# A change to a kernel

A Trainium2 kernel in raw Bass. Each change is traced through the code before it is run; then its result is given, and at the end why.

## The inputs

From the reference program:

~~~python
kernel_name = 'mk_sandwich_d1_jaxref_r8_e87f48'
~~~

The reference program's inputs, by name, type and shape:

~~~text
L0_attn_hidden_states: float32 [1, 2048, 256]
L0_attn_Wqkv_w: float32 [4096, 256]
L0_attn_Wqkv_b: float32 [4096]
L0_attn_lambda_q1: float32 [128]
L0_attn_lambda_k1: float32 [128]
L0_attn_lambda_q2: float32 [128]
L0_attn_lambda_k2: float32 [128]
L0_attn_subln_w: float32 [256]
L0_attn_out_w: float32 [256, 2048]
L0_attn_out_b: float32 [256]
L0_ffn_SU_ug: float32 [256]
L0_ffn_SU_dp: float32 [1024]
L0_ffn_Wscale_ug: float32 [2048]
L0_ffn_Wscale_dp: float32 [256]
L0_ffn_W_up: float32 [1024, 256]
L0_ffn_W_gate: float32 [1024, 256]
L0_ffn_W_down: float32 [256, 1024]
~~~

## The kernel

This version passes the check below. Parts that the changes do not touch are left out, as marked.

~~~python
import math
from collections import deque
from contextlib import ExitStack
from dataclasses import dataclass
import concourse.bass as bass
from concourse import mybir
F32 = mybir.dt.float32
F32R = mybir.dt.float32r
F16 = mybir.dt.float16
ALU = mybir.AluOpType
ACT = mybir.ActivationFunctionType
X = mybir.AxisListType.X
P = 128
SEQ = 2048
HID = 256
D = 128
NQH = 16
NKH = 8
GROUPS = NKH // 2
INTER = 1024
JT = INTER // 128
TILES = SEQ // P
CT = HID // P
LAMBDA_INIT = 0.8 - 0.6 * math.exp(-0.3 * 1)
SCALE = float(D) ** -0.5
EPS = 1e-5
BANK = 512
QB = BANK // P
DUOS = TILES
ALL_DUOS = GROUPS * DUOS
CHUNKS = 5
NS = 4
WORK_BANKS = 8 - NS
E1_ROOM = 10 * BANK
E2_ROOM = 7 * BANK
PT_ROOM = 6 * BANK
TURNS = 8
HALF_MAX = 32768.0
O_UNIT = 2048.0
X_UNIT = 8.0
MASKED = -1e30
LOWEST = -3e38
HIGHEST = 3e38
K_CHUNKS = SEQ // BANK
V_UNITS = TILES // 2
K_COL = NQH
SUBLN_COL = K_COL + NKH
WS_COL = SUBLN_COL + CT
SU_COL = WS_COL + 2 * JT
SUD_COL = SU_COL + CT
COLS = SUD_COL + JT
PAIR_ORDER = (3, 7, 4, 2, 5, 1, 6, 0)
LAST_ORDER = (0, 7, 1, 6, 2, 5, 3, 4)
FIRST_HALF = 3
QUERY_AT = 3
LATE_FIRST = False
GATED_EARLY = 8
FIRST_STEPS = (
# ... lines 59 to 67 left out
WITH_GATED = {
# ... lines 69 to 77 left out
AHEAD = {}
BY_VECTOR = ()
QUEUE_LAGS = {"Z": 1}
SCALAR_LAGS = {}
VECTOR_LAGS = {"Z": 1, "F": 1, "FH": 1, "U": 1}
FFN_CHUNKS = SEQ // BANK
def chunk_tiles(c):
    return (2 * c, 2 * c + 1, TILES - 2 - 2 * c, TILES - 1 - 2 * c)
def pair_of(u):
    return (LAST_ORDER if u // (DUOS // 2) == GROUPS - 1 else PAIR_ORDER)[u % (DUOS // 2)]
def chunk_blocks(i):
    n = i + 1
    k = -(-n // QB)
    return [n // k + (c < n % k) for c in range(k)]
def first_key(i, c):
    return P * sum(chunk_blocks(i)[:c])
def duo_chunks(d):
    out = []
    e = 2 * pair_of(d // 2) + d % 2
    for n, (i, s) in enumerate(sorted(((TILES - 1 - e, 0), (e, 1)))):
        blocks = chunk_blocks(i)
        for c, b in enumerate(blocks):
            out.append((2 * d + n, s, i, c, b * P, c + 1 == len(blocks)))
    assert len(out) == CHUNKS
    return out
LAG = {"ACT": 0.17, "DVE": 0.14, "POOL": 0.1, "SP": 0.0}
SCORE_US, VALUE_US = 0.00129, 0.00257
@dataclass
class Op:
# ... lines 107 to 112 left out
    lag: float = 0.0
def ring(widths, room, restart=None):
    at, placed, live, blockers = 0, [], [], []
    for q, w in enumerate(widths):
        if q == restart:
            at = room // 2
        if at + w > room:
            at = 0
        blockers.append([x for x, a, b in live if a < at + w and at < b])
        live = [(x, a, b) for x, a, b in live if not (a < at + w and at < b)] + [(q, at, at + w)]
        placed.append(at)
        at += w
    return placed, blockers
def chunk_widths():
    return [c[4] for d in range(ALL_DUOS) for c in duo_chunks(d)]
def score_use(d, m, j):
    return CHUNKS * (2 * d + m) + j
def plan():
# ... lines 131 to 134 left out
    steps, orders, done = [], {e: [] for e in ("ACT", "DVE", "POOL", "SP")}, set()
# ... lines 136 to 141 left out
    def duo_of(q):
        return divmod(q, CHUNKS)
    def add(line, engine, kind, what, us, after, rank, lag=0.0):
        waiting.setdefault((engine, line), deque()).append(
            (count[0], Op(engine, kind, what, us, tuple(after), rank, lag)))
        count[0] += 1
    def spawn(kind, what):
        pe = ("PE", kind, what)
        if kind == "S":
            d, m, j = what
            o, s, i, c, w, last = duo_chunks(d)[j]
            q = CHUNKS * d + j
            unit = [] if d % DUOS else [("DVE", "CU", d // DUOS)]
            add("S", "DVE", "S", what, (0.17 if last else 0.07) + 0.00104 * w + (0.25 if last and c else 0), [pe] + unit, 0)
            if last:
                own = [jj for jj, ch in enumerate(duo_chunks(d)) if ch[0] == o]
                for jj in own:
                    qq, ww = CHUNKS * d + jj, duo_chunks(d)[jj][4]
                    room = [("DVE", "SPLIT", duo_of(x)) for x in e1_blockers[qq]] if m == 0 else \
                        [("SP", "SPLIT", duo_of(x)) for x in e2_blockers[qq]]
                    add("E", "ACT", "E", (d, m, jj), 0.23 + 0.00084 * ww, [("DVE", "S", what)] + room, 1)
                if m == 1:
                    add("I", "DVE", "SUMS", o, 0.1, [("ACT", "E", (d, 1, own[-1]))], 0)
                    add("I", "DVE", "INV", o, 0.08, [("DVE", "SUMS", o)], 0)
                    add("I", "POOL", "GAIN", o, 0.56, [("DVE", "INV", o)] + ([] if o else [("DVE", "LAM2", None)]), 0)
                    for jj in own:
                        qq, ww = CHUNKS * d + jj, duo_chunks(d)[jj][4]
                        room = [("PE", "PV", duo_of(x)) for x in pt_blockers[qq]]
                        add("A", "ACT", "E2", (d, jj), 0.19 + 0.00083 * ww, [("POOL", "GAIN", o)], 3)
                        add("M", "POOL", "MIX", (d, jj), 0.19 + 0.00212 * ww, [("POOL", "GAIN", o)], 2)
                        add("H", "ACT", "SPLIT", (d, jj), 0.19 + 0.00083 * ww, [("POOL", "MIX", (d, jj))], 2)
                        add("L", "DVE", "SPLIT", (d, jj), 0.13 + 0.00104 * ww, [("ACT", "SPLIT", (d, jj))], 2)
                        add("T", "SP", "SPLIT", (d, jj), 0.3 + 0.002 * ww, [("DVE", "SPLIT", (d, jj))] + room, 0, 2.2)
        elif kind == "PV":
            o, last = duo_chunks(what[0])[what[1]][0], duo_chunks(what[0])[what[1]][5]
            if last:
                add("P", "ACT", "SQ", o, 0.37, [pe] + ([("DVE", "VE", o - 4)] if o >= 4 else []), 0)
                add("N", "DVE", "VE", o, 0.13, [("ACT", "SQ", o)], 0)
                add("N", "POOL", "OT", o, 0.55, [("DVE", "VE", o)] + ([("DVE", "OL", o - 4)] if o >= 4 else []), 0)
                add("R", "ACT", "OH", o, 0.37, [("POOL", "OT", o)] + ([("SP", "OX", o - 4)] if o >= 4 else []), 0)
                add("R", "DVE", "OL", o, 0.4, [("ACT", "OH", o)], 0)
                add("X", "SP", "OX", o, 1.2, [("DVE", "OL", o)] + ([("PE", "OP", o - 4)] if o >= 4 else []), 0, 2.2)
        elif kind == "OP":
            add("Q", "DVE", "OP", what, 0.4, [pe], 1)
            if what % (2 * DUOS) >= 2 * DUOS - 2 and what // (2 * DUOS) + 1 < GROUPS:
                steps_of("WO", (what // (2 * DUOS) + 1, next(ch[1] for ch in duo_chunks(what // 2) if ch[0] == what)))
            tile = next(ch[2] for ch in duo_chunks(what // 2) if ch[0] == what)
            add("D", "SP", "OP", what, 0.1, [("DVE", "OP", what)], 1)
        elif kind == "QP":
            add("Q", "ACT", "QP", what, 0.37, [pe], 0)
            add("Q", "DVE", "QP", what, 0.4, [("ACT", "QP", what)], 1)
        elif kind == "K":
            add("K", "ACT", "K", what, 0.58, [pe], 0)
# ... lines 195 to 213 left out
        elif kind in ("WQ", "WK", "WV"):
# ... lines 215 to 246 left out
                need = [("DVE", "OP", last_visit[chunk_tiles(c)[x]]) for x in (2 * half, 2 * half + 1)] if part == 0 \
# ... lines 248 to 286 left out
    def steps_of(kind, what):
        steps.append((kind, what))
        spawn(kind, what)
    def output_users(what):
        g, s = what
        if g == 0:
            return []
        return [o for o in range(2 * DUOS * g - 2, 2 * DUOS * g)
                if next(ch[1] for ch in duo_chunks(o // 2) if ch[0] == o) == s]
# ... lines 296 to 328 left out
                [x for c in range(2) for x in norm_steps(c, (0, 1, "add", 2, 3))]
# ... lines 330 to 365 left out
            return [("SP", "OX", what), ("DVE", "WO", (what // (2 * DUOS), tile_part(what)))]
# ... lines 367 to 384 left out
        if kind in ("G", "U"):
# ... lines 386 to 389 left out
        if kind in ("N", "DB") and what[0:1] == (2,) if kind == "N" else kind == "DB":
            return [("DVE", "OP", 2 * ALL_DUOS - 9)]
        return []
    def tile_part(o):
        return next(ch[1] for ch in duo_chunks(o // 2) if ch[0] == o)
    def pe_us(kind, what):
        if kind == "S":
            return SCORE_US * duo_chunks(what[0])[what[1 + 1]][4] + 0.01
        if kind == "PV":
            return VALUE_US * duo_chunks(what[0])[what[1]][4] + 0.02
        if kind == "IDLE":
            return 0.11 * what
        return {"OP": 0.66, "OV": 0.12, "QP": 0.67, "K": 1.32, "V": 1.33, "X": 0.44, "Z": 0.45, "F": 0.47, "G": 1.41,
                "U": 1.41, "CV": 0.24}.get(kind, 0.0)
    def bank_use(kind, what):
        return ("PV", duo_chunks(what[0])[what[1]][0]) if kind == "PV" else (kind, what)
    def may_start(kind, what):
        if any(x not in done for x in needs(kind, what)):
            return False
        use = bank_use(kind, what)
        if kind in evicted and use not in bank_of:
            last = min(latest, key=lambda x: x[0])[1]
            if last is not None and (*evicted[last[0]].split(), last[1]) not in done:
                return False
        return True
    def start_pe():
        for stream in (outputs, scores, norms, folds, products, gated) if LATE_FIRST else \
                (scores, outputs, norms, folds, products, gated):
            while stream and pe_us(*stream[0]) == 0.0 and may_start(*stream[0]):
                steps_of(*stream.popleft())
            if stream and may_start(*stream[0]) and pe_us(*stream[0]) > 0.0:
                kind, what = stream.popleft()
                use = bank_use(kind, what)
                if kind in evicted:
                    if use not in bank_of:
                        bank_of[use] = min(range(len(latest)), key=lambda b: latest[b][0])
                    held = kind == "PV" and not duo_chunks(what[0])[what[1]][5]
                    latest[bank_of[use]] = (10 ** 6 if held else len(steps), use)
                steps_of(kind, what)
                us = pe_us(kind, what)
                free_at["PE"] = now[0] + us
                busy["PE"] += us
                ending.append((now[0] + us + 0.12, count[0], ("PE", kind, what)))
                ending.append((now[0] + us, count[0] + 0.5, None))
                count[0] += 1
                return True
        return False
    def start(engine):
# ... lines 438 to 445 left out
        _, _, op = min(heads, key=lambda x: x[:2])
        line = next(line for (e, _), line in waiting.items() if e == engine and line and line[0][1] is op)
        line.popleft()
        orders[engine].append((op.kind, op.what))
# ... lines 450 to 474 left out
        done.update(name for at, _, name in ending if at <= now[0] + 1e-9 and name)
# ... lines 476 to 480 left out
def norm_steps(c, parts):
    return [("NA", (c, half)) if part == "add" else ("N", (c, part, half)) for part in parts for half in range(2)]
# ... lines 483 to 502 left out
def with_lags(steps, lags):
    placed = []
    for n, (kind, what) in enumerate(steps):
        lag = lags.get(kind, 0)
        placed.append((n + lag + (0.25 if lag else 0), (kind, what)))
    return [step for _, step in sorted(placed, key=lambda p: p[0])]
def placer(nc, first, end=229344):
    at = [first]
    def place(name, shape, dt=F32):
        size = 2 if dt is F16 else 4
        for n in shape[1:]:
            size *= n
        made = nc.alloc_sbuf_tensor_at(name, shape, dt, offset=at[0])
        at[0] += -(-size // 32) * 32
        assert at[0] <= end, (name, at[0])
        return made
    place.at = lambda: at[0]
    return place
def build(nc, hidden, w_qkv, w_o, cols, rows, lams, w_ug, w_d, out):
    x_tiles = hidden[0].rearrange("(t p) c -> p t c", p=P)
    out_tiles = out[0].rearrange("(t p) c -> p t c", p=P)
    steps, orders, _, _ = plan()
# ... lines 525 to 530 left out
    with ExitStack() as whole:
        def semaphores(stack, *names):
            return [stack.enter_context(nc.semaphore(n)) for n in names]
        whole.enter_context(nc.allow_non_contiguous_dma(reason="short columns of biases and scales"))
        S = [whole.enter_context(nc.psum_tensor(f"score_bank{b}", [P, BANK], F32)) for b in range(NS)]
        T = [whole.enter_context(nc.psum_tensor(f"turn_bank{b}", [P, BANK], F32)) for b in range(2)]
        O = whole.enter_context(nc.psum_tensor("sum_bank", [P, BANK], F32))
        R = whole.enter_context(nc.psum_tensor("proj_bank", [P, BANK], F32))
# ... lines 539 to 547 left out
        with ExitStack() as att:
# ... lines 549 to 637 left out
            def raw_w(f):
                return w_raw[:, f % 2, :].rearrange("p (ct n) -> p ct n", ct=CT)
# ... lines 640 to 642 left out
            def wug(f, co):
                return ((k_hi[:, co, 3 * BANK:], k_hi[:, co, 2 * BANK:3 * BANK]),
                        (spare[:, 12 + co, :], spare[:, 14 + co, :]),
                        (wq_lo[:, co, :], w2_lo[:, co, :]),
                        (spare[:, 10 + co, :], w3_lo[:, co, :]))[f]
# ... lines 648 to 668 left out
            def in_halves(jt, c):
                return jt >= 6 or (c % 2 == 1 and jt < 2)
            def h_source(c, jt, ap):
                return ap.rearrange("p (a n) -> p a n", a=2) if in_halves(jt, c) else ap
            def h_tile(c, jt, lo, tt):
                ap = h_of(c, jt)[lo]
                if in_halves(jt, c):
                    return ap[:, tt // 2, tt % 2 * P:(tt % 2 + 1) * P]
                return ap[:, tt * P:(tt + 1) * P]
# ... lines 678 to 700 left out
            (rows_landed, lam_landed, cols_landed, w_landed, ident_base, ident_ready, mask_ready, stat_step,
             stats_ready, rstd_step, rstd_ready, xn_act, xn_dve, lam_dots, lam_exps, lam_step, lam_ready, b_ready, w_hi, w_lo,
             s_full, s_act, s_dve, t_full, t_hi, t_lo, r_full, r_hi, r_free, kv_full, kv_act, kv_dve, v_lo,
             neg_ready, raw_ready, sums_ready, ratio_step, ratio_ready, gain_ready, e2_scaled, e2_act, p_pool, p_hi, p_lo, pv_done, o_hi, o_lo,
             msq_ready, rms_step, rms_ready) = semaphores(
                att, "rows_landed", "lam_landed", "cols_landed", "w_landed", "ident_base", "ident_ready", "mask_ready",
                "stat_step", "stats_ready", "rstd_step", "rstd_ready", "xn_act", "xn_dve", "lam_dots", "lam_exps", "lam_step",
# ... lines 708 to 711 left out
            (had_step, had_ready, scales_ready, folded_ready, wt_hi_ready, wt_lo_ready, xr_landed, n_step, n_scaled, n_added, n_pool,
             y_rstd, z_rstd, z_ready, wsd_landed, wd_landed, wd_pool, wd_dve, g_full, u_full, g_act, h_ready,
             h_hi_ready, h_lo_ready, d_full, d_half_ready, d_sum_ready, d_stats, d_aggr, d_var, d_centred, d_rstd, d_final) = semaphores(
# ... lines 715 to 717 left out
                "d_sum_ready", "d_stats", "d_aggr", "d_var", "d_centred", "d_rstd", "d_final")
            ones_ready, sqq_ready, unit_step, unit_ready, sq_ready, bound_full, bound_read, bound_step, scale_ready, bv_ready, eps_step, eps_ready = semaphores(
                att, "ones_ready", "sqq_ready", "unit_step", "unit_ready", "sq_ready", "bound_full", "bound_read", "bound_step", "scale_ready", "bv_ready",
                "eps_step", "eps_ready")
            oq_ready, o_full, o_read, o_step, so_ready, subln_ready = semaphores(
                att, "oq_ready", "o_full", "o_read", "o_step", "so_ready", "subln_ready")
            turned_o = semaphores(att, *[f"turned_o{n}" for n in range(4)])
# ... lines 725 to 740 left out
                if kind in ("WQ", "WK", "WV", "WO"):
                    w_use[kind, what] = len(w_use)
                if kind == "OP":
                    tile = next(ch[2] for ch in duo_chunks(what // 2) if ch[0] == what)
                    first_visit[what] = tile not in seen
                    seen.add(tile)
                    last_visit[tile] = what
                    if first_visit[what]:
                        last_first_visit = what
            neg_use = {}
            for d in range(ALL_DUOS):
                for m in range(2):
                    for o, _, _, c, _, last in duo_chunks(d):
                        if last and c > 0:
                            neg_use[o, m] = len(neg_use)
            scaled_by_act = {x: n for n, x in enumerate([x for k, x in orders["ACT"] if k == "E2"])}
            scaled_by_pool = {x: n for n, x in enumerate([x for k, x in orders["POOL"] if k == "E2"])}
            WORK = (T[0], T[1], R, O)
            latest = [(-4, None), (-3, None), (-2, None), (-1, None)][:WORK_BANKS]
# ... lines 760 to 771 left out
            def bank_for(*use):
                return WORK[bank_of[use]]
            def wait_turned(eng, q):
                eng.wait_ge(turned[q % TURNS], 16 * (q // TURNS + 1))
            def e1_of(q, w):
                return e1_all[:, e1_places[q]:e1_places[q] + w]
            def e2_of(q, w):
                return e2_all[:, e2_places[q]:e2_places[q] + w]
            def halves_of(q, w):
                at = 2 * e2_places[q]
                return p16[:, at:at + w], p16[:, at + w:at + 2 * w], p16[:, at:at + 2 * w]
            def tile_of(o):
                return next(ch[1:3] for ch in duo_chunks(o // 2) if ch[0] == o)
# ... lines 785 to 789 left out
            def q_cols(i):
                return (i % 2) * P
            def first_q_token(u, s):
                first = 2 * pair_of(u)
                return (TILES - 2 - first) * P if s == 0 else first * P
            block = att.enter_context(nc.Block())
            @block.sync
            def _(sp):
# ... lines 798 to 808 left out
                def load_input(c):
                    a, b = chunk_tiles(c)[0], chunk_tiles(c)[2]
                    sp.dma_start(z[:, 0:2, :], x_tiles[:, a:a + 2, :]).then_inc(xr_landed, 16)
                    sp.dma_start(z[:, 2:4, :], x_tiles[:, b:b + 2, :]).then_inc(xr_landed, 16)
                outputs_split = {g: 0 for g in range(GROUPS)}
                for kind, what in orders["SP"] + with_lags(tail, QUEUE_LAGS):
                    if kind == "SPLIT":
# ... lines 816 to 818 left out
                        if q >= TURNS or pt_blockers[q]:
                            sp.wait_ge(pv_done, max([q - TURNS, *pt_blockers[q]]) + 1)
                        at = 2 * pt_places[q]
                        sp.dma_start_transpose(p16T[:, at:at + 2 * w].rearrange("p (b n) -> p b n", n=P),
# ... lines 823 to 825 left out
                    elif kind == "OX":
                        o = what
                        sp.wait_ge(o_lo, o + 1)
                        if o >= 4:
                            sp.wait_ge(r_full, r_use["OP", o - 4] + 1)
                        sp.dma_start_transpose(oT16[:, o % 4, :].rearrange("p (b n) -> p b n", n=P), o16[:, o % 4, :])\
                          .then_inc(turned_o[o % 4], 16)
                    elif kind == "WV":
                        sp.wait_ge(w_lo, max(w_use[x, what] for x in ("WQ", "WK", "WV") if (x, what) in w_use) + 1)
                        if ("WQ", what) in w_use:
                            sp.wait_ge(w_lo, w_use["WQ", what] + 1)
                        sp.dma_start(w_raw[:, 0, :], w_o[what]).then_inc(w_landed, 16)
                    elif kind == "WO":
                        g = what[0]
                        outputs_split[g] += 1
                        if outputs_split[g] == 2:
                            sp.wait_ge(w_lo, max(w_use["WO", (g, s)] for s in range(2)) + 1)
                            if g + 1 < GROUPS:
                                sp.dma_start(w_raw[:, :, :], w_qkv[g + 1]).then_inc(w_landed, 16)
# ... lines 845 to 847 left out
                    elif kind == "OP" and what == last_first_visit:
                        sp.wait_ge(r_free, r_use["OP", last_first_visit] + 1)
                        sp.dma_start(wsd_row[:, :], rows[GROUPS + 1:GROUPS + 2, :].broadcast_to([P, HID]))\
                          .then_inc(wsd_landed, 16)
# ... lines 852 to 870 left out
            def _(pe):
                def free_bank(*use):
                    last = before[use]
                    if last and last[0] == "CV":
                        pe.wait_ge(bound_read, last[1] + 1)
                    elif last and last[0] == "OV":
                        pe.wait_ge(o_read, last[1] + 1)
                    elif last and last[0] in ("Z", "F", "X"):
                        pe.wait_ge(t_lo, t_use[last] + 1)
                    elif last and last[0] in ("QP", "OP"):
                        pe.wait_ge(r_free, r_use[last] + 1)
                    elif last and last[0] in ("K", "V"):
                        pe.wait_ge(kv_dve, kv_use[last] + 1)
                    elif last and last[0] == "DN":
                        pe.wait_ge(d_sum_ready, last[1] + 1)
                    elif last:
                        pe.wait_ge(o_lo, last[1] + 1)
                    return bank_for(*use)
                def score_bank(k):
                    if k >= NS:
                        pe.wait_ge(s_act, k - NS + 1)
                        pe.wait_ge(s_dve, k - NS + 1)
                    return S[k % NS]
                pe.wait_ge(ident_ready, 1)
                for kind, what in steps:
                    if kind == "IDLE":
                        for n in range(what):
# ... lines 898 to 907 left out
                    elif kind == "S":
# ... lines 909 to 926 left out
                        if d % 2 == 0:
                            pe.wait_ge(r_free, r_use["QP", (d // 2, s, m)] + 1)
                        pe.matmul(bank[:, 0:w], ql, kh, start=False, stop=True).then_inc(s_full, 1)
                    elif kind == "CV":
                        pe.wait_ge(sq_ready, 5 * what + 5)
# ... lines 932 to 935 left out
                        pe.matmul(bank[:, 0:3], ones[:, :], w_sq[:, :], start=True, stop=False)
                        pe.matmul(bank[:, 0:3], ones[:, :], wb_sq[:, :], start=False, stop=True).then_inc(bound_full, 1)
                    elif kind == "PV":
                        d, j = what
# ... lines 940 to 945 left out
                        for b in range(w // P):
# ... lines 947 to 951 left out
                            mm = pe.matmul(bank[:, 0:HID], lo, v16[:, kt, 0, :], start=False, stop=(kt == i))
                        mm.then_inc(pv_done, 1)
                    elif kind == "K":
                        g, m, c = what
# ... lines 956 to 1079 left out
            def _(act):
                def exponential(d, m, j):
# ... lines 1082 to 1088 left out
                    if m == 0 and e1_blockers[q]:
                        act.wait_ge(p_lo, max(e1_blockers[q]) + 1)
                    if m == 1:
                        for x in e2_blockers[q]:
# ... lines 1093 to 1095 left out
                    act.activation(e, S[k % NS][:, 0:w], ACT.Exp, bias=negmx[:, d % 2, m, s:s + 1],
                                   scale=-1.0 if alone else unit[:, g], accum_out=ssum[:, d % 4, s, m, c:c + 1]).then_inc(s_act, 1)
                act.dma_start(x_in[:, 2:4, :], x_tiles[:, 2:4, :]).then_inc(x_landed[0], 16)
                act.dma_start(x_in[:, 6:8, :], x_tiles[:, 6:8, :]).then_inc(x_landed[1], 16)
                act.dma_start(w_raw[:, :, 0:BANK], w_qkv[0][:, :, 0:BANK]).then_inc(w_landed, 16)
                act.dma_start(x_in[:, 12:16, :], x_tiles[:, 12:16, :]).then_inc(x_landed[3], 16)
                for kind, what in orders["ACT"] + with_lags(tail, SCALAR_LAGS):
                    if kind == "E":
                        exponential(*what)
                    elif kind == "E2":
# ... lines 1106 to 1108 left out
                        act.wait_ge(ratio_ready, o + 1)
                        act.activation(e, e, ACT.Copy, scale=ratio[:, d % 4, s:s + 1]).then_inc(e2_act, 1)
                    elif kind == "SPLIT":
                        d, j = what
                        o, s, _, _, w, _ = duo_chunks(d)[j]
                        q = CHUNKS * d + j
                        act.wait_ge(gain_ready, o + 1)
                        act.wait_ge(p_pool, q + 1)
                        act.activation(halves_of(q, w)[0], e1_of(q, w), ACT.Copy,
                                       scale=gain[:, d % 4, s:s + 1]).then_inc(p_hi, 1)
                    elif kind == "SQ":
                        o = what
                        act.wait_ge(pv_done, max(CHUNKS * (o // 2) + j for j, ch in enumerate(duo_chunks(o // 2))
                                                 if ch[0] == o) + 1)
                        if o >= 4:
                            act.wait_ge(rms_step, o - 3)
                        act.activation(o_half[:, o % 2, :], bank_for("PV", o)[:, 0:HID], ACT.Square,
                                       scale=float(2 * D) ** -0.5 / O_UNIT, accum_out=msq[:, o % 4:o % 4 + 1])\
                           .then_inc(msq_ready, 1)
                    elif kind == "OH":
                        o = what
                        act.wait_ge(rms_ready, o + 1)
                        if o >= 4:
                            act.wait_ge(turned_o[o % 4], 16 * (o // 4))
                        act.activation(o16[:, o % 4, 0:HID], bank_for("PV", o)[:, 0:HID], ACT.Copy,
                                       scale=rms[:, o % 4:o % 4 + 1]).then_inc(o_hi, 1)
                    elif kind == "OQ":
                        act.wait_ge(w_landed, 16 * (2 * what + 2))
                        if what == 0:
                            act.wait_ge(subln_ready, 1)
                        for n in range(2 * CT):
                            if n >= 2:
                                act.wait_ge(oq_ready, 4 * what + n - 1)
                            act.activation(o_sum[:, n % 2, :], w_raw[:, 0, n * HID:(n + 1) * HID], ACT.Square,
                                           scale=subln_s[:, n % CT:n % CT + 1], accum_out=o_sq[:, what, n:n + 1])\
                               .then_inc(oq_ready, 1)
                    elif kind == "QP":
                        u, s, m = what
                        act.wait_ge(r_full, r_use[kind, what] + 1)
                        head = u // (DUOS // 2) * 4 + 2 * s + m
                        if u % (DUOS // 2) == 0:
# ... lines 1150 to 1166 left out
                    elif kind == "NX":
                        act.wait_ge(rstd_ready, what + 1)
                        for t in range(4 * what, 4 * what + 2):
                            act.activation(x_in[:, t, :], x_in[:, t, :], ACT.Identity, bias=shift[:, t:t + 1],
                                           scale=rstd[:, t:t + 1]).then_inc(xn_act, 1)
                    elif kind == "X":
                        q, ct = divmod(what, CT)
                        act.wait_ge(t_full, t_use[kind, what] + 1)
                        act.activation(x16[:, 0, ct, q * BANK:(q + 1) * BANK], bank_for(kind, what)[:, :], ACT.Copy,
                                       scale=X_UNIT).then_inc(t_hi, 1)
                    elif kind == "CQ":
                        act.wait_ge(w_landed, 16 * (2 * what + 1))
# ... lines 1179 to 1183 left out
                    elif kind == "WQ":
                        act.wait_ge(scale_ready, 2 * what + 2)
                        if what > 0:
                            act.wait_ge(r_full, r_use["QP", (DUOS // 2 * what - 1, 1, 1)] + 1)
                        act.activation(wq16[:, 0, :, :], w_raw[:, :, 0:BANK], ACT.Copy,
                                       scale=w_scale[:, 0:1]).then_inc(w_hi, 1)
                    elif kind == "WK":
                        act.wait_ge(scale_ready, 2 * what + 2)
                        if what > 0:
                            act.wait_ge(kv_full, kv_use["V", (what - 1, V_UNITS - 1)] + 1)
                        act.activation(wkv16[:, 0, :, 0:HID], w_raw[:, :, BANK:BANK + HID], ACT.Copy,
                                       scale=w_scale[:, 1:2]).then_inc(w_hi, 1)
                    elif kind == "WV":
                        act.wait_ge(scale_ready, 2 * what + 2)
                        act.activation(wkv16[:, 0, :, HID:2 * HID], w_raw[:, :, BANK + HID:2 * BANK], ACT.Copy,
                                       scale=w_scale[:, 2:3]).then_inc(w_hi, 1)
                    elif kind == "WO":
                        g, s = what
                        act.wait_ge(so_ready, g + 1)
                        if g > 0:
                            act.wait_ge(r_full, max(r_use["OP", o] for o in range(2 * DUOS * g - 2, 2 * DUOS * g)
                                                    if tile_of(o)[0] == s) + 1)
                        for et in range(CT):
# ... lines 1207 to 1290 left out
            def _(dve):
                def d_product(n):
                    return d_sum[:, n % 2, :] if n < TILES - 1 else bank_for("DN", n)[:, 0:HID]
                def finish(n):
                    x, tile = n % 2, chunk_tiles(n // QB)[n % QB]
                    dve.wait_ge(d_centred, n + 1)
                    dve.wait_ge(d_rstd, n + 1)
                    if n >= 4:
                        dve.wait_ge(stored[n % 4], 16 * (n // 4))
                    dve.scalar_tensor_tensor(out=d_out[:, n % 4, 0:HID], in0=d_sum[:, x, :], scalar=d_rs[:, x:x + 1],
                                             in1=acc[:, tile, :], op0=ALU.mult, op1=ALU.add).then_inc(d_final, 1)
                for kind, what in orders["DVE"] + with_lags(tail, VECTOR_LAGS):
                    if kind == "S":
# ... lines 1304 to 1325 left out
                        if last and c > 0:
                            dve.wait_ge(s_dve, k + 1)
                            dve.tensor_reduce(neg_raw[:, d % 2, m, s:s + 1], mx[:, d % 2, m, s, 0:c + 1], X,
                                              ALU.max, negate=True).then_inc(raw_ready, 1)
                            dve.wait_ge(raw_ready, neg_use[o, m] + 1)
                            dve.tensor_tensor(negmx[:, d % 2, m, s:s + 1], neg_raw[:, d % 2, m, s:s + 1], unit[:, g],
# ... lines 1332 to 1366 left out
                    elif kind == "CU":
# ... lines 1368 to 1371 left out
                        dve.wait_ge(unit_step, 2 * what + 1)
                        dve.reciprocal(both[:, 1:2], both[:, 0:1]).then_inc(unit_step, 1)
                        dve.wait_ge(unit_step, 2 * what + 2)
                        dve.tensor_scalar(unit[:, g], both[:, 1:2], SCALE, None, ALU.mult).then_inc(unit_ready, 1)
                        dve.tensor_scalar(neg_unit[:, g], both[:, 1:2], -SCALE, None, ALU.mult).then_inc(unit_ready, 1)
                    elif kind == "OL":
                        o = what
                        dve.wait_ge(o_hi, o + 1)
                        dve.scalar_tensor_tensor(out=o16[:, o % 4, HID:2 * HID], in0=bank_for("PV", o)[:, 0:HID],
                                                 scalar=rms[:, o % 4:o % 4 + 1], in1=o16[:, o % 4, 0:HID],
                                                 op0=ALU.mult, op1=ALU.subtract).then_inc(o_lo, 1)
                    elif kind == "OS":
                        dve.wait_ge(o_full, what + 1)
                        if what > 0:
                            dve.wait_ge(so_ready, what)
                        dve.tensor_reduce(o_bound[:, 0:1], bank_for("OV", what)[:, 0:4], X, ALU.add).then_inc(o_read, 1)
                    elif kind == "QP":
                        u, s, m = what
                        dve.wait_ge(r_hi, n_qp[what] + 1)
                        head = u // (DUOS // 2) * 4 + 2 * s + m
                        dve.scalar_tensor_tensor(out=q16[:, u % 2, s, m, 1, :], in0=bank_for(kind, what)[:, 0:HID],
                                                 scalar=col[:, head:head + 1], in1=q16[:, u % 2, s, m, 0, :],
                                                 op0=ALU.add, op1=ALU.subtract).then_inc(r_free, 1)
                    elif kind == "K":
                        g, m, c = what
# ... lines 1397 to 1417 left out
                        dve.wait_ge(kv_act, kv_use["V", what] + 1)
                        dve.tensor_tensor(v16[:, 2 * v:2 * v + 2, 1, :],
                                          v_sum[:, n_v[what] % 2, :].rearrange("p (t n) -> p t n", t=2),
                                          v16[:, 2 * v:2 * v + 2, 0, :], ALU.subtract)\
                           .then_inc(v_lo, 1)
                    elif kind == "OP":
                        o, u = what, r_use[kind, what]
                        _, i = tile_of(o)
                        dve.wait_ge(r_full, u + 1)
                        if o % (2 * DUOS) == 0:
                            dve.wait_ge(so_ready, o // (2 * DUOS) + 1)
                        dve.wait_ge(r_free, u)
                        so_far = out_b_row[:, :] if first_visit[o] else acc[:, i, :]
                        dve.scalar_tensor_tensor(out=acc[:, i, :], in0=bank_for(kind, o)[:, 0:HID],
                                                 scalar=out_unit[:, o // (2 * DUOS):o // (2 * DUOS) + 1], in1=so_far,
                                                 op0=ALU.mult, op1=ALU.add).then_inc(r_free, 1)
                    elif kind == "LN":
                        dve.wait_ge(x_landed[what], 32 if what < 2 else 16)
                        for t in range(4 * what, 4 * what + 4):
                            dve.bn_stats(stats[:, t, :], x_in[:, t, :]).then_inc(stat_step, 1)
                        dve.wait_ge(stat_step, 4 * what + 4)
                        for t in range(4 * what, 4 * what + 4):
                            dve.bn_aggr(mv[:, t, :], stats[:, t, :]).then_inc(stats_ready, 1)
                    elif kind == "X":
# ... lines 1442 to 1452 left out
                    elif kind in ("WQ", "WK", "WV"):
# ... lines 1454 to 1460 left out
                        if kind == "WQ" and what == 0:
                            dve.tensor_scalar(subln_s[:, :], col[:, SUBLN_COL:SUBLN_COL + CT], 1.0 - LAMBDA_INIT,
                                              None, ALU.mult).then_inc(subln_ready, 1)
                    elif kind == "WO":
                        g, s = what
# ... lines 1466 to 1480 left out
                    elif kind == "LAM2":
# ... lines 1482 to 1488 left out
                        dve.scalar_tensor_tensor(out=lam_abs[:, 0:1], in0=neg_lam[:, :], scalar=-1.0, in1=neg_lam[:, :],
                                                 op0=ALU.mult, op1=ALU.max).then_inc(lam_step, 1)
                        dve.wait_ge(lam_step, 3)
                        dve.tensor_scalar(lam_abs[:, 1:2], lam_abs[:, 0:1], 1.0, None, ALU.add).then_inc(lam_step, 1)
                        dve.wait_ge(lam_step, 4)
                        dve.reciprocal(lam_abs[:, 2:3], lam_abs[:, 1:2]).then_inc(lam_step, 1)
# ... lines 1495 to 1528 left out
                    elif kind == "N" and what[1] % 2 == 0:
# ... lines 1530 to 1532 left out
                        if part == 0:
                            dve.wait_ge(r_free, max(r_use["OP", last_visit[t]] for _, t in pair) + 1)
                            if c > 0:
                                dve.wait_ge(z_rstd, c)
# ... lines 1537 to 1562 left out
                    elif kind == "DN":
# ... lines 1564 to 1575 left out
                        dve.bn_aggr(d_mv[:, x, :], d_st[:, x, :]).then_inc(d_aggr, 1)
                        dve.wait_ge(d_aggr, what + 1)
                        dve.tensor_scalar(d_ve[:, x:x + 1], d_mv[:, x, 1:2], EPS, None, ALU.add).then_inc(d_var, 1)
                        dve.tensor_scalar(d_sum[:, x, :], d_product(what), d_mv[:, x, 0:1], None,
                                          ALU.subtract).then_inc(d_centred, 1)
                        if what >= 1:
                            finish(what - 1)
                    elif kind == "DEND":
                        finish(TILES - 1)
                    elif kind == "VE":
                        o = what
                        c, g = slice(o % 4, o % 4 + 1), o // (2 * DUOS)
                        dve.wait_ge(msq_ready, o + 1)
                        if o % (2 * DUOS) == 0:
                            dve.wait_ge(eps_ready, g + 1)
                        if o >= 4:
                            dve.wait_ge(rms_ready, o - 3)
                        dve.tensor_scalar(rms_b[:, c], msq[:, c], eps_v[:, g:g + 1], None, ALU.add).then_inc(rms_step, 1)
                    elif kind == "SUMS":
                        o = what
                        d, chunks = o // 2, [ch for ch in duo_chunks(o // 2) if ch[0] == o]
                        s, nch = chunks[0][1], len(chunks)
                        last_j = max(j for j, ch in enumerate(duo_chunks(d)) if ch[0] == o)
                        dve.wait_ge(s_act, s_use(d, 1, last_j) + 1)
                        if o >= 8:
                            dve.wait_ge(ratio_ready, o - 7)
                            dve.wait_ge(gain_ready, o - 7)
# ... lines 1603 to 1609 left out
            def _(pool):
                def mix(d, j):
                    o, s, _, _, w, _ = duo_chunks(d)[j]
                    q = CHUNKS * d + j
                    a, b = e1_of(q, w), e2_of(q, w)
                    if (d, j) in scaled_by_act:
                        pool.wait_ge(e2_act, scaled_by_act[d, j] + 1)
                    else:
                        pool.wait_ge(e2_scaled, scaled_by_pool[d, j] + 1)
                    pool.tensor_tensor(a, a, b, ALU.add).then_inc(p_pool, 1)
                def norm(o):
                    c = slice(o % 4, o % 4 + 1)
                    pool.wait_ge(rms_step, o + 1)
                    if o >= 4:
                        pool.wait_ge(o_lo, o - 3)
                    pool.tensor_tensor(rms[:, c], rms_b[:, c], half_neg[:, 0:1], ALU.pow)\
                        .then_inc(rms_ready, 1)
                def floor(g):
                    c = slice(g, g + 1)
                    pool.tensor_scalar(eps_root[:, :], scale[:, g, 2:3], full[:, 1:2], 0.0, ALU.mult, ALU.add)\
                        .then_inc(eps_step, 1)
                    pool.wait_ge(eps_step, g + 1)
                    pool.tensor_tensor(eps_v[:, c], eps_root[:, :], eps_root[:, :], ALU.mult).then_inc(eps_ready, 1)
                pool.memset(ident[:, :], 0.0).then_inc(ident_base, 1)
                pool.memset(mask[:, :], 0.0).then_inc(ident_base, 1)
# ... lines 1635 to 1642 left out
                for kind, what in orders["POOL"] + tail:
# ... lines 1644 to 1669 left out
                        pool.tensor_tensor(v16[:, 2 * v:2 * v + 2, 1, :],
                                           v_sum[:, n_v[what] % 2, :].rearrange("p (t n) -> p t n", t=2),
                                           v16[:, 2 * v:2 * v + 2, 0, :], ALU.subtract)\
                            .then_inc(v_lo, 1)
                    elif kind == "OS":
                        g = slice(what, what + 1)
                        pool.wait_ge(o_read, what + 1)
                        pool.tensor_scalar(o_bound[:, 1:2], o_bound[:, 0:1], 1.0, 1e-24, ALU.mult, ALU.add)\
                            .then_inc(o_step, 1)
                        pool.wait_ge(o_step, 4 * what + 1)
                        pool.tensor_tensor(o_bound[:, 2:3], o_bound[:, 1:2], half_neg[:, 0:1], ALU.pow)\
                            .then_inc(o_step, 1)
                        pool.wait_ge(o_step, 4 * what + 2)
                        pool.tensor_scalar(o_scale[:, g], o_bound[:, 2:3], HALF_MAX, 0.0, ALU.mult, ALU.add)\
                            .then_inc(o_step, 1)
                        pool.tensor_scalar(out_unit[:, g], o_bound[:, 1:2], o_bound[:, 2:3], 1.0 / (HALF_MAX * O_UNIT),
                                           ALU.mult, ALU.mult).then_inc(o_step, 1)
                        pool.wait_ge(o_step, 4 * what + 4)
                        pool.tensor_scalar(subln_o[:, what, :], subln_s[:, :], o_scale[:, g], 0.0, ALU.mult, ALU.add)\
                            .then_inc(so_ready, 1)
                    elif kind == "CS":
                        g = what
                        pool.wait_ge(bound_read, g + 1)
                        if g > 0:
                            pool.wait_ge(scale_ready, 2 * g)
                            pool.wait_ge(w_lo, max(w_use[x, g - 1] for x in ("WQ", "WK", "WV")) + 1)
                        pool.tensor_tensor(root[:, :], bound[:, :], half_neg[:, 0:3], ALU.pow).then_inc(bound_step, 1)
                        pool.wait_ge(bound_step, g + 1)
# ... lines 1698 to 1713 left out
                        if g > 0:
                            pool.wait_ge(eps_ready, g)
                            floor(g)
                    elif kind == "LAM":
# ... lines 1718 to 1772 left out
                    elif kind == "DB" and what < 8:
# ... lines 1774 to 1779 left out
                        else:
                            pool.wait_ge(wd_pool, 2 if what < 6 else 4)
                            pool.wait_ge(p_lo, CHUNKS * ALL_DUOS)
                            units, op = slice(what // 6 * 2, what // 6 * 2 + 2), what % 2
                            pool.tensor_tensor(wd_b[:, units, op * HID:(op + 1) * HID], wd_a[:, units, 0:HID],
# ... lines 1785 to 1809 left out
_INS = ['hidden', 'w_qkv', 'w_o', 'cols', 'rows', 'lams', 'w_ug', 'w_d']
# ... lines 1811 to 1832 left out
def kernel(**inputs):
# ... lines 1834 to 1840 left out
    for name in _INS:
        a = _np.ascontiguousarray(laid[name])
        arrays[f"in_{name}_dram"] = a
        args.append(nc.dram_tensor(f"in_{name}_dram", a.shape, _mybir.dt.from_np(a.dtype), kind="ExternalInput").ap())
    out = nc.dram_tensor("out_0_dram", (1, SEQ, HID), _mybir.dt.float32, kind="ExternalOutput").ap()
# ... lines 1846 to 1849 left out
~~~

## The check

Each version is built for the chip and then run in the instruction-level simulator with its race detector on. The run must end, and the outputs must be finite and agree with the reference within bounds. A version can fail by a data race, a semaphore race, a deadlock, NaN or inf, wrong values, a read of memory that it has not written, or a refusal by the build. The simulator fills memory that was never written with NaN and refuses most reads of bytes that still belong to an earlier tile. The race detector takes semaphore waits and drains, with what follows from them, as order. Queue order serves between TensorE's matmuls and transposes, except in the row-tile case below; on another engine it does not order a compute instruction's write after an earlier compute instruction's read, whatever the distance. It also counts as data races, when nothing orders them, two engines on one PSUM bank and 32-partition quadrant, reads included; two matmuls from different row tiles of one tiling mode into one bank and quadrant; and two Pool instructions in which different Q7 cores both read or both write the same 16 partitions, the cores being counted from each operand's start partition. A wait on an engine's compute instruction covers its earlier compute instructions. Most reads of SBUF or PSUM bytes last written under another tensor's name are refused, padding included.

## Change 1, to the kernel above

~~~diff
--- before.py
+++ after.py
@@ -37,6 +37,7 @@
 TURNS = 8
 HALF_MAX = 32768.0
 O_UNIT = 2048.0
+O_SHRINK = 2.0 ** -15
 X_UNIT = 8.0
 MASKED = -1e30
 LOWEST = -3e38
@@ -159,7 +160,7 @@
                     qq, ww = CHUNKS * d + jj, duo_chunks(d)[jj][4]
                     room = [("DVE", "SPLIT", duo_of(x)) for x in e1_blockers[qq]] if m == 0 else \
                         [("SP", "SPLIT", duo_of(x)) for x in e2_blockers[qq]]
-                    add("E", "ACT", "E", (d, m, jj), 0.23 + 0.00084 * ww, [("DVE", "S", what)] + room, 1)
+                    add("E", "ACT", "E", (d, m, jj), 0.32 + 0.00084 * ww, [("DVE", "S", what)] + room, 1)
                 if m == 1:
                     add("I", "DVE", "SUMS", o, 0.1, [("ACT", "E", (d, 1, own[-1]))], 0)
                     add("I", "DVE", "INV", o, 0.08, [("DVE", "SUMS", o)], 0)
@@ -175,14 +176,14 @@
         elif kind == "PV":
             o, last = duo_chunks(what[0])[what[1]][0], duo_chunks(what[0])[what[1]][5]
             if last:
-                add("P", "ACT", "SQ", o, 0.37, [pe] + ([("DVE", "VE", o - 4)] if o >= 4 else []), 0)
-                add("N", "DVE", "VE", o, 0.13, [("ACT", "SQ", o)], 0)
-                add("N", "POOL", "OT", o, 0.55, [("DVE", "VE", o)] + ([("DVE", "OL", o - 4)] if o >= 4 else []), 0)
-                add("R", "ACT", "OH", o, 0.37, [("POOL", "OT", o)] + ([("SP", "OX", o - 4)] if o >= 4 else []), 0)
+                add("P", "ACT", "SQ", o, 0.37, [pe] + ([("POOL", "OT", o - 4)] if o >= 4 else []), 0)
+                add("P", "ACT", "OH", o, 0.28, [pe] + ([("SP", "OX", o - 4)] if o >= 4 else []), 0)
+                scaled = [("POOL", "OS", o // (2 * DUOS))] if o % (2 * DUOS) == 0 else []
+                add("N", "POOL", "OT", o, 0.85, [("ACT", "SQ", o)] + scaled + ([("DVE", "OP", o - 4)] if o >= 4 else []), 1)
                 add("R", "DVE", "OL", o, 0.4, [("ACT", "OH", o)], 0)
                 add("X", "SP", "OX", o, 1.2, [("DVE", "OL", o)] + ([("PE", "OP", o - 4)] if o >= 4 else []), 0, 2.2)
         elif kind == "OP":
-            add("Q", "DVE", "OP", what, 0.4, [pe], 1)
+            add("Q", "DVE", "OP", what, 0.4, [pe, ("POOL", "OT", what)], 1)
             if what % (2 * DUOS) >= 2 * DUOS - 2 and what // (2 * DUOS) + 1 < GROUPS:
                 steps_of("WO", (what // (2 * DUOS) + 1, next(ch[1] for ch in duo_chunks(what // 2) if ch[0] == what)))
             tile = next(ch[2] for ch in duo_chunks(what // 2) if ch[0] == what)
@@ -747,6 +748,7 @@
                     last_visit[tile] = what
                     if first_visit[what]:
                         last_first_visit = what
+            last_part = {ch[0]: CHUNKS * d + j for d in range(ALL_DUOS) for j, ch in enumerate(duo_chunks(d))}
             neg_use = {}
             for d in range(ALL_DUOS):
                 for m in range(2):
@@ -1118,20 +1120,19 @@
                                        scale=gain[:, d % 4, s:s + 1]).then_inc(p_hi, 1)
                     elif kind == "SQ":
                         o = what
-                        act.wait_ge(pv_done, max(CHUNKS * (o // 2) + j for j, ch in enumerate(duo_chunks(o // 2))
-                                                 if ch[0] == o) + 1)
+                        act.wait_ge(pv_done, last_part[o] + 1)
                         if o >= 4:
-                            act.wait_ge(rms_step, o - 3)
+                            act.wait_ge(rms_ready, o - 3)
                         act.activation(o_half[:, o % 2, :], bank_for("PV", o)[:, 0:HID], ACT.Square,
                                        scale=float(2 * D) ** -0.5 / O_UNIT, accum_out=msq[:, o % 4:o % 4 + 1])\
                            .then_inc(msq_ready, 1)
                     elif kind == "OH":
                         o = what
-                        act.wait_ge(rms_ready, o + 1)
+                        act.wait_ge(pv_done, last_part[o] + 1)
                         if o >= 4:
                             act.wait_ge(turned_o[o % 4], 16 * (o // 4))
                         act.activation(o16[:, o % 4, 0:HID], bank_for("PV", o)[:, 0:HID], ACT.Copy,
-                                       scale=rms[:, o % 4:o % 4 + 1]).then_inc(o_hi, 1)
+                                       scale=O_SHRINK).then_inc(o_hi, 1)
                     elif kind == "OQ":
                         act.wait_ge(w_landed, 16 * (2 * what + 2))
                         if what == 0:
@@ -1378,7 +1379,7 @@
                         o = what
                         dve.wait_ge(o_hi, o + 1)
                         dve.scalar_tensor_tensor(out=o16[:, o % 4, HID:2 * HID], in0=bank_for("PV", o)[:, 0:HID],
-                                                 scalar=rms[:, o % 4:o % 4 + 1], in1=o16[:, o % 4, 0:HID],
+                                                 scalar=O_SHRINK, in1=o16[:, o % 4, 0:HID],
                                                  op0=ALU.mult, op1=ALU.subtract).then_inc(o_lo, 1)
                     elif kind == "OS":
                         dve.wait_ge(o_full, what + 1)
@@ -1424,12 +1425,11 @@
                         o, u = what, r_use[kind, what]
                         _, i = tile_of(o)
                         dve.wait_ge(r_full, u + 1)
-                        if o % (2 * DUOS) == 0:
-                            dve.wait_ge(so_ready, o // (2 * DUOS) + 1)
+                        dve.wait_ge(rms_ready, o + 1)
                         dve.wait_ge(r_free, u)
                         so_far = out_b_row[:, :] if first_visit[o] else acc[:, i, :]
                         dve.scalar_tensor_tensor(out=acc[:, i, :], in0=bank_for(kind, o)[:, 0:HID],
-                                                 scalar=out_unit[:, o // (2 * DUOS):o // (2 * DUOS) + 1], in1=so_far,
+                                                 scalar=rms[:, o % 4:o % 4 + 1], in1=so_far,
                                                  op0=ALU.mult, op1=ALU.add).then_inc(r_free, 1)
                     elif kind == "LN":
                         dve.wait_ge(x_landed[what], 32 if what < 2 else 16)
@@ -1582,15 +1582,6 @@
                             finish(what - 1)
                     elif kind == "DEND":
                         finish(TILES - 1)
-                    elif kind == "VE":
-                        o = what
-                        c, g = slice(o % 4, o % 4 + 1), o // (2 * DUOS)
-                        dve.wait_ge(msq_ready, o + 1)
-                        if o % (2 * DUOS) == 0:
-                            dve.wait_ge(eps_ready, g + 1)
-                        if o >= 4:
-                            dve.wait_ge(rms_ready, o - 3)
-                        dve.tensor_scalar(rms_b[:, c], msq[:, c], eps_v[:, g:g + 1], None, ALU.add).then_inc(rms_step, 1)
                     elif kind == "SUMS":
                         o = what
                         d, chunks = o // 2, [ch for ch in duo_chunks(o // 2) if ch[0] == o]
@@ -1618,10 +1609,16 @@
                         pool.wait_ge(e2_scaled, scaled_by_pool[d, j] + 1)
                     pool.tensor_tensor(a, a, b, ALU.add).then_inc(p_pool, 1)
                 def norm(o):
-                    c = slice(o % 4, o % 4 + 1)
+                    c, g = slice(o % 4, o % 4 + 1), o // (2 * DUOS)
+                    pool.wait_ge(msq_ready, o + 1)
+                    if o % (2 * DUOS) == 0:
+                        pool.wait_ge(eps_ready, g + 1)
+                        pool.wait_ge(o_step, 5 * g + 5)
+                    if o >= 4:
+                        pool.wait_ge(r_free, r_use["OP", o - 4] + 1)
+                    pool.tensor_scalar(rms_b[:, c], msq[:, c], eps_v[:, g:g + 1], out_unit[:, g:g + 1], ALU.add, ALU.mult)\
+                        .then_inc(rms_step, 1)
                     pool.wait_ge(rms_step, o + 1)
-                    if o >= 4:
-                        pool.wait_ge(o_lo, o - 3)
                     pool.tensor_tensor(rms[:, c], rms_b[:, c], half_neg[:, 0:1], ALU.pow)\
                         .then_inc(rms_ready, 1)
                 def floor(g):
@@ -1676,15 +1673,16 @@
                         pool.wait_ge(o_read, what + 1)
                         pool.tensor_scalar(o_bound[:, 1:2], o_bound[:, 0:1], 1.0, 1e-24, ALU.mult, ALU.add)\
                             .then_inc(o_step, 1)
-                        pool.wait_ge(o_step, 4 * what + 1)
+                        pool.wait_ge(o_step, 5 * what + 1)
                         pool.tensor_tensor(o_bound[:, 2:3], o_bound[:, 1:2], half_neg[:, 0:1], ALU.pow)\
                             .then_inc(o_step, 1)
-                        pool.wait_ge(o_step, 4 * what + 2)
+                        pool.wait_ge(o_step, 5 * what + 2)
                         pool.tensor_scalar(o_scale[:, g], o_bound[:, 2:3], HALF_MAX, 0.0, ALU.mult, ALU.add)\
                             .then_inc(o_step, 1)
-                        pool.tensor_scalar(out_unit[:, g], o_bound[:, 1:2], o_bound[:, 2:3], 1.0 / (HALF_MAX * O_UNIT),
-                                           ALU.mult, ALU.mult).then_inc(o_step, 1)
-                        pool.wait_ge(o_step, 4 * what + 4)
+                        pool.tensor_scalar(o_bound[:, 1:2], o_bound[:, 2:3], HALF_MAX * O_UNIT * O_SHRINK, 0.0,
+                                           ALU.mult, ALU.add).then_inc(o_step, 1)
+                        pool.wait_ge(o_step, 5 * what + 4)
+                        pool.tensor_tensor(out_unit[:, g], o_bound[:, 1:2], o_bound[:, 1:2], ALU.mult).then_inc(o_step, 1)
                         pool.tensor_scalar(subln_o[:, what, :], subln_s[:, :], o_scale[:, g], 0.0, ALU.mult, ALU.add)\
                             .then_inc(so_ready, 1)
                     elif kind == "CS":
~~~

### Trace

1. Inventory of the hunks, in order.
 - A constant `O_SHRINK` = 2^-15 appears.
 - The planned cost of `E` rises.
 - Plan entries change: `VE` on DVE is gone, `SQ` follows `OT(o-4)`, `OH` joins line P behind `SQ`, `OT` follows `SQ`, `OS` and `OP(o-4)`, and `OP` on DVE follows `OT(o)`.
 - A dict `last_part` is added.
 - `SQ` waits `rms_ready`. `OH` waits `pv_done`, and both `OH` and `OL` scale by the constant into `o16`.
 - DVE `OP` waits `rms_ready` and scales by `rms`.
 - The `VE` block is removed.
 - `norm` gains the two-scalar operation on `rms_b`, with waits on `msq_ready`, `eps_ready`, `o_step` and `r_free`.
 - Pool `OS` makes five `o_step` increments, reuses `o_bound[:, 1:2]` and redefines `out_unit`.

2. Algebra. With b = `o_bound[:, 1:2]`, the old output was O·rms·w·(H·b^-0.5) times sqrt(b)/(H·U), which is O·rms·w/U. Now PE sees O·S·w·H·b^-0.5. The new `out_unit` is (b^-0.5·H·U·S)^2, and H·U·S = 2^15·2^11·2^-15 = 2048. `rms` = ((msq+eps)·2048²/b)^-0.5 = rms_old·sqrt(b)/2048. The product is O·S·w·H·rms_old/2048 = O·rms_old·w/U. Both agree. `msq` keeps its scale, so `eps_v` still matches it.

3. Does O·2^-15 fit fp16? The lines defining `gain` and the V scale are partly hidden. Operands held in fp16 under `HALF_MAX` = 2^15, with weights of total at most 2^15, would give |O| ≤ 2^30 and a half of at most 2^15, under 65504. Small rows lose nothing soon, because a high and a low half are kept. The factor 2^-15 matches that bound exactly. Nothing printed contradicts it, though it is not proved either.

4. `o_step` counts. For what=0 the increments are: b to 1, pow to 2, `o_scale` to 3, the rewrite of `o_bound[:, 1:2]` to 4, `out_unit` to 5. For what=1 the first wait is 6 = 5+1, then 7, then 9. For what=3 they are 16, 17 and 19. The rewrite overwrites what pow read, and `wait_ge(o_step, 5 * what + 2)` stands between. `out_unit` reads the rewrite after count 5·what+4, and `subln_o` reads `o_scale`, the third. All three are ordered.

5. Does the next group's first write of `o_bound[:, 1:2]` race the last read by `out_unit`? Pool waits `o_read`. DVE `OS` waited `so_ready >= what`, raised by `subln_o`, which was issued on Pool after `out_unit`; a wait on it covers that earlier instruction. The chain holds.

6. `norm` at o=0 waits `msq_ready` 1, `eps_ready` 1 and `o_step` 5. At o=32 it waits `o_step` 10, and at o=96 it waits 20. `eps_v` and `out_unit` are Pool's own writes, now waited on by Pool itself. Both pointer scalars come from `place`-style per-group SBUF columns used as fp32 before. GpSimd touches no PSUM here. At o=5, `r_free` for `OP(1)` protects `rms[:, 1]` from DVE's read. `OP(1)` waited `rms_ready` 2, so the earlier pow read of `rms_b[:, 1]` is finished as well.

7. `msq`: `SQ(4)` waits `rms_ready >= 1`. The pow of `norm(0)` raised it after waiting `rms_step` 1, so the read of `msq[:, 0]` is done. At o=127 the wait is 124, the pow of 123. Correct slot.

8. The removed `VE` carried the waits `msq_ready`, `eps_ready` and `rms_ready o-3`. The first two moved into `norm`; the third protected `rms_b`, covered in step 6. The removed `o_lo` wait in `norm` protected `rms` from `OL`, which no longer reads it. DVE `OP` lost `so_ready`, which guarded `out_unit`; `rms_ready o+1` replaces it through `norm`.

9. PSUM bank of PV(o). `SQ` and `OH` are both on ACT after `pv_done`; `last_part[o]` keeps the last j, the same number as the old `max`. Is `OL` on DVE kept off `SQ`? Line P is a FIFO with `SQ(o)` before `OH(o)`, and `OL` waits `o_hi >= o+1`, which covers both. `free_bank` waits `o_lo`, so PE enters only after all three. No bank conflict appears.

10. `o16`. `OH(o)` waits `turned_o` at 16·(o//4), the full count of the DMA transpose for o-4, and `OL` follows `OH`. `OX` waits `o_lo`. Both halves are covered.

11. `o_half[:, o % 2, :]` is rewritten by `SQ(o)` after `SQ(o-2)`, while the direct wait reaches only o-4. Formerly `OH(o-2)` waited `rms_ready`, which implied `SQ(o-2)` complete; that wait is gone. `OQ` waits on `oq_ready` for its own two-slot scratch, so such overwrites deserve an order. Indirect order in the middle: `OL(o-2)` on DVE waits `o_hi`, and ACT's later `E` follows a DVE `S`, with a whole duo of chunks between. Near o=126 and 127 no `E` may remain. There, `OP(o-2)` on PE before the last PV of o would carry it through `turned_o` and `o_lo` into `pv_done`. The outputs order is left out, so this tail is only probable. Nobody reads `o_half` in the printed lines, and both writes come from one in-order ACT queue.

12. Deadlock. Is `OT(32g)` able to block the work that makes `OS(g)`? `OV(g)` must precede `OP(32g)` through WO and `so_ready`, and it needs nothing from `OT(32g)`. The plan lists ("POOL","OS",g) before `OT`, `OT(o)` before DVE `OP(o)`, and `OP(o-4)` before `OT(o)`. `SQ(o)` needs `OT(o-4)`, which needs `OP(o-8)`, far behind on PE. The recursion only goes backwards. `eps_ready` for g>0 comes from `CS(g)`, ahead of group g's queries. `floor(0)` is called in lines left out, as is part of `needs`, where a stale `VE` name would stall the plan; none is seen.

13. Builder rules. `Copy` with an immediate scale and `scalar_tensor_tensor` with an immediate and one PSUM input are ordinary forms. Pool add then mult with two fp32 `[P,1]` scalars matches the engine's two-scalar instruction. `rms` as an fp32 pointer for `OP` replaces another fp32 column.

14. Weighing. No certain fault is found. The riskiest access is the `o_half` overwrite, closed in the middle of the run by `dve.wait_ge(o_hi, o + 1)` and ACT's later waits on DVE, and less visibly at the tail. Behind it stands the fp16 range of O·2^-15. The forecast is that the version passes.

Verdict before the run: it passes the check (chance of passing: 77 in 100).

### Result

The version passed the check. It also gave the right result on a Trainium2 chip.

## Why change 1 passed

A near version failed with a data race:

~~~text
PsumBankConflict: PSUM bank conflict (core 0): DVE READ(sum_bank) and the earlier Activation READ(sum_bank) both use PSUM bank 6, partitions 0-31, and nothing orders them: the earlier instruction is Activation instruction #81 and engine DVE is only synchronized with Activation instructions through #80.
Prior Instruction I-13255 : ACT Activation wait:S[pv_done]>=2 out=[dt.float32@o_half_89_set:[[512, 128], [1, 256]], dt.float32@few_95_set:[[120, 128], [1, 1]]] in=[dt.float32@sum_bank_set:[[512, 128], [1, 256]], 0, 0.000030517578125, 0] func=ActivationFunctionType.Square  update:S[msq_ready]++1
[cut]
~~~

From that version to this one:

~~~diff
--- before.py
+++ after.py
@@ -177,6 +177,6 @@
             o, last = duo_chunks(what[0])[what[1]][0], duo_chunks(what[0])[what[1]][5]
             if last:
+                add("P", "ACT", "SQ", o, 0.37, [pe] + ([("POOL", "OT", o - 4)] if o >= 4 else []), 0)
                 add("P", "ACT", "OH", o, 0.28, [pe] + ([("SP", "OX", o - 4)] if o >= 4 else []), 0)
-                add("P", "ACT", "SQ", o, 0.37, [pe] + ([("POOL", "OT", o - 4)] if o >= 4 else []), 0)
                 scaled = [("POOL", "OS", o // (2 * DUOS))] if o % (2 * DUOS) == 0 else []
                 add("N", "POOL", "OT", o, 0.85, [("ACT", "SQ", o)] + scaled + ([("DVE", "OP", o - 4)] if o >= 4 else []), 1)
@@ -412,6 +412,4 @@
             last = min(latest, key=lambda x: x[0])[1]
             if last is not None and (*evicted[last[0]].split(), last[1]) not in done:
-                return False
-            if last is not None and last[0] == "PV" and ("ACT", "SQ", last[1]) not in done:
                 return False
         return True
@@ -890,5 +888,4 @@
                     elif last:
                         pe.wait_ge(o_lo, last[1] + 1)
-                        pe.wait_ge(msq_ready, last[1] + 1)
                     return bank_for(*use)
                 def score_bank(k):
~~~

`SQ` and `OL` both read `bank_for("PV", o)`, on ScalarE and VectorE. `OL` waits only on `dve.wait_ge(o_hi, o + 1)`, and `o_hi` is raised by `OH`. The bank stays safe because `add("P", "ACT", "SQ", ...)` comes before `add("P", "ACT", "OH", ...)` on one line, whose heads leave by `line.popleft()`. A wait on `OH` covers the earlier `SQ`. PE then enters through `pe.wait_ge(o_lo, last[1] + 1)`, which inherits both.

The near version queued `OH` first. Its message shows DVE synchronized through Activation instruction #80 while the Activation read is #81, `ActivationFunctionType.Square`, so `SQ`; #80 is likely `OH` and the DVE read likely `OL`. Its extra `pe.wait_ge(msq_ready, last[1] + 1)` guarded PE only. With the order swapped, this wait has no work left.

Before the change, `OH` waited on `rms_ready`, which followed `VE` and so `msq_ready`; that chain ordered `SQ` before `OL`. The change cut it.

The rule, that two engines may not read one bank and quadrant unordered, is in the check and the message. The Trainium skill's PSUM page agrees: ScalarE and VectorE reads of one bank and quadrant at the same time raise `PSUM_COLLISION` and mostly return wrong data. The passing version also ran correctly on a chip; the near version on a chip: not run.

The trace in hindsight. The forecast was right. Step 9 decided it: `SQ(o)` before `OH(o)` on line P, `OL` waiting `o_hi`, `free_bank` waiting `o_lo`. Step 14 ranked the `o_half` overwrite as the riskiest access, while the near version failed at the bank of step 9. Step 3 guessed the range of O·2^-15 from hidden scales; step 12 used left-out parts of `needs` and of the Pool loop; step 11 called the tail only probable. The pass settles these for the tested inputs: no deadlock, no race on `o_half`, values in bounds, and the chip result agrees.

To carry over. When a change makes two ScalarE readers of one PSUM bank independent of each other, check that the semaphore the VectorE reader waits on is raised by the later-issued of the two, or that it waits on both, since a wait on a compute instruction covers the earlier compute instructions of its engine, not the later ones.
